# Rescheduling of the FFN pipeline across the vector, scalar and tensor engines, with a shared `prepare` stage run two batches ahead

A Trainium2 kernel in raw Bass, reviewed for correctness before it was run.

## The reference

~~~python
import numpy as np
import jax
import jax.numpy as jnp
def _softmax(x, axis=-1):
    return jax.nn.softmax(x, axis=axis)
def _gelu(x):
    return jax.nn.gelu(x, approximate=True)
def _silu(x):
    return jax.nn.silu(x)
def _sigmoid(x):
    return jax.nn.sigmoid(x)
def _layernorm(x, axis=-1, eps=1e-05):
    m = jnp.mean(x, axis=axis, keepdims=True)
    v = jnp.var(x, axis=axis, keepdims=True)
    return (x - m) / jnp.sqrt(v + eps)
def _scatter_add(tgt, idx, src, axis=0):
    return tgt.at[idx].add(src)
def _segment_sum(src, seg, n):
    return jax.ops.segment_sum(src, seg, n)
kernel_name = 'mk_hybrid_d1_jaxref_r8_5f7747'
def setup_inputs(seed: int=0):
    np.random.seed(seed)
    _w = jnp.asarray
    def _L0_attn_a_setup():
        import jax, jax.numpy as jnp
        import numpy as np
        HEADS = 16
        PHI = (1.0 + np.sqrt(5.0)) / 2.0
        def phi_bias(L):
            pos = jnp.arange(L, dtype=jnp.float32) * PHI % 1.0
            dist = jnp.abs(pos[:, None] - pos[None, :])
            return jnp.log(jnp.exp(-dist) + 1e-08)
        key = jax.random.key(seed)
        k1, k2, k3, k4 = jax.random.split(key, 4)
        B, L, D = (2, 256, 128)
        x = jax.random.normal(k1, (B, L, D), dtype=jnp.float32)
        w_qkv = jax.random.normal(k2, (D, 3 * D), dtype=jnp.float32) * D ** (-0.5)
        w_proj = jax.random.normal(k3, (D, D), dtype=jnp.float32) * D ** (-0.5)
        b_proj = jax.random.normal(k4, (D,), dtype=jnp.float32) * 0.01
        return {'x': x, 'w_qkv': w_qkv, 'w_proj': w_proj, 'b_proj': b_proj}
    _L0_attn_a_in = _L0_attn_a_setup()
    def _L0_attn_b_setup():
        import jax, jax.numpy as jnp
        import numpy as np
        import math
        B, N, DIM, H, DH, NNULL = (2, 256, 128, 16, 64, 2)
        SCALE = 8.0
        LN_EPS = 1e-05
        def _alibi_slopes(heads):
            start = 2.0 ** (-2.0 ** (-(math.log2(heads) - 3)))
            return np.array([start * start ** i for i in range(heads)], dtype=np.float32)
        def _l2norm(t):
            n = jnp.sqrt(jnp.sum(t * t, axis=-1, keepdims=True))
            return t / jnp.maximum(n, 1e-12)
        key = jax.random.key(seed)
        ks = jax.random.split(key, 6)
        inner = H * DH
        return {'x': jax.random.normal(ks[0], (B, N, DIM), dtype=jnp.float32), 'norm_g': jnp.ones((DIM,), jnp.float32), 'norm_b': jnp.zeros((DIM,), jnp.float32), 'Wq': jax.random.normal(ks[1], (DIM, inner), jnp.float32) * 0.02, 'Wkv': jax.random.normal(ks[2], (DIM, 2 * inner), jnp.float32) * 0.02, 'q_scale': jnp.ones((DH,), jnp.float32), 'k_scale': jnp.ones((DH,), jnp.float32), 'null_kv': jax.random.normal(ks[3], (H, 2 * NNULL, DH), jnp.float32), 'Wout': jax.random.normal(ks[4], (inner, DIM), jnp.float32) * 0.02}
    _L0_attn_b_in = _L0_attn_b_setup()
    def _L0_ffn_setup():
        import jax, jax.numpy as jnp
        import numpy as np
        B, S, H, F, E = (8, 256, 128, 512, 8)
        INIT_LAMBDA = 0.2
        key = jax.random.key(seed)
        ks = jax.random.split(key, 12)
        std = 0.02
        return {'hidden_states': jax.random.normal(ks[0], (B, S, H), jnp.float32), 'gate_w1': jax.random.normal(ks[1], (H, H), jnp.float32) * 0.01, 'gate_b1': jnp.zeros((H,), jnp.float32), 'gate_w2': jax.random.normal(ks[2], (E, H), jnp.float32) * 0.01, 'gate_b2': jnp.full((E,), INIT_LAMBDA, jnp.float32), 'W1': jax.random.normal(ks[3], (F, H), jnp.float32) * std, 'b1': jax.random.normal(ks[4], (F,), jnp.float32) * std, 'W2': jax.random.normal(ks[5], (H, F), jnp.float32) * std, 'b2': jax.random.normal(ks[6], (H,), jnp.float32) * std, 'TW1': jax.random.normal(ks[7], (E, F, H), jnp.float32) * std, 'Tb1': jax.random.normal(ks[8], (E, F), jnp.float32) * std, 'TW2': jax.random.normal(ks[9], (E, H, F), jnp.float32) * std, 'Tb2': jax.random.normal(ks[10], (E, H), jnp.float32) * std}
    _L0_ffn_in = _L0_ffn_setup()
    _d = {'L0_attn_a_x': _L0_attn_a_in['x'], 'L0_attn_a_w_qkv': _L0_attn_a_in['w_qkv'], 'L0_attn_a_w_proj': _L0_attn_a_in['w_proj'], 'L0_attn_a_b_proj': _L0_attn_a_in['b_proj'], 'L0_attn_b_norm_g': _L0_attn_b_in['norm_g'], 'L0_attn_b_norm_b': _L0_attn_b_in['norm_b'], 'L0_attn_b_Wq': _L0_attn_b_in['Wq'], 'L0_attn_b_Wkv': _L0_attn_b_in['Wkv'], 'L0_attn_b_q_scale': _L0_attn_b_in['q_scale'], 'L0_attn_b_k_scale': _L0_attn_b_in['k_scale'], 'L0_attn_b_null_kv': _L0_attn_b_in['null_kv'], 'L0_attn_b_Wout': _L0_attn_b_in['Wout'], 'L0_ffn_gate_w1': _L0_ffn_in['gate_w1'], 'L0_ffn_gate_b1': _L0_ffn_in['gate_b1'], 'L0_ffn_gate_w2': _L0_ffn_in['gate_w2'], 'L0_ffn_gate_b2': _L0_ffn_in['gate_b2'], 'L0_ffn_W1': _L0_ffn_in['W1'], 'L0_ffn_b1': _L0_ffn_in['b1'], 'L0_ffn_W2': _L0_ffn_in['W2'], 'L0_ffn_b2': _L0_ffn_in['b2'], 'L0_ffn_TW1': _L0_ffn_in['TW1'], 'L0_ffn_Tb1': _L0_ffn_in['Tb1'], 'L0_ffn_TW2': _L0_ffn_in['TW2'], 'L0_ffn_Tb2': _L0_ffn_in['Tb2']}
    _x0 = _d['L0_attn_a_x']
    _d['L0_attn_a_x'] = jax.random.normal(jax.random.fold_in(jax.random.key(seed), 1), (4, 1024, 128), dtype=_x0.dtype)
    del _x0
    return _d
def reference(L0_attn_a_x, L0_attn_a_w_qkv, L0_attn_a_w_proj, L0_attn_a_b_proj, L0_attn_b_norm_g, L0_attn_b_norm_b, L0_attn_b_Wq, L0_attn_b_Wkv, L0_attn_b_q_scale, L0_attn_b_k_scale, L0_attn_b_null_kv, L0_attn_b_Wout, L0_ffn_gate_w1, L0_ffn_gate_b1, L0_ffn_gate_w2, L0_ffn_gate_b2, L0_ffn_W1, L0_ffn_b1, L0_ffn_W2, L0_ffn_b2, L0_ffn_TW1, L0_ffn_Tb1, L0_ffn_TW2, L0_ffn_Tb2):
    def _L0_attn_a_ref(x, w_qkv, w_proj, b_proj):
        import jax, jax.numpy as jnp
        import numpy as np
        HEADS = 16
        PHI = (1.0 + np.sqrt(5.0)) / 2.0
        def phi_bias(L):
            pos = jnp.arange(L, dtype=jnp.float32) * PHI % 1.0
            dist = jnp.abs(pos[:, None] - pos[None, :])
            return jnp.log(jnp.exp(-dist) + 1e-08)
        B, L, D = x.shape
        H = HEADS
        Dh = D // H
        scale = Dh ** (-0.5)
        qkv = (x @ w_qkv).reshape(B, L, 3, H, Dh)
        q = jnp.transpose(qkv[:, :, 0], (0, 2, 1, 3))
        k = jnp.transpose(qkv[:, :, 1], (0, 2, 1, 3))
        v = jnp.transpose(qkv[:, :, 2], (0, 2, 1, 3))
        attn = jnp.einsum('bhid,bhjd->bhij', q, k) * scale
        attn = attn + phi_bias(L)[None, None]
        attn = jax.nn.softmax(attn, axis=-1)
        out = jnp.einsum('bhij,bhjd->bhid', attn, v)
        out = jnp.transpose(out, (0, 2, 1, 3)).reshape(B, L, D)
        return out @ w_proj + b_proj
    def _L0_attn_b_ref(x, norm_g, norm_b, Wq, Wkv, q_scale, k_scale, null_kv, Wout):
        import jax, jax.numpy as jnp
        import numpy as np
        import math
        B, N, DIM, H, DH, NNULL = (2, 256, 128, 16, 64, 2)
        SCALE = 8.0
        LN_EPS = 1e-05
        def _alibi_slopes(heads):
            start = 2.0 ** (-2.0 ** (-(math.log2(heads) - 3)))
            return np.array([start * start ** i for i in range(heads)], dtype=np.float32)
        def _l2norm(t):
            n = jnp.sqrt(jnp.sum(t * t, axis=-1, keepdims=True))
            return t / jnp.maximum(n, 1e-12)
        b, n, dim = x.shape
        h, dh, nn = (H, DH, NNULL)
        j = n + nn
        mu = jnp.mean(x, axis=-1, keepdims=True)
        var = jnp.mean((x - mu) ** 2, axis=-1, keepdims=True)
        xn = (x - mu) * jax.lax.rsqrt(var + LN_EPS) * norm_g + norm_b
        q = (xn @ Wq).reshape(b, n, h, dh).transpose(0, 2, 1, 3)
        kv = x @ Wkv
        k, v = jnp.split(kv, 2, axis=-1)
        k = k.reshape(b, n, h, dh).transpose(0, 2, 1, 3)
        v = v.reshape(b, n, h, dh).transpose(0, 2, 1, 3)
        null = null_kv.reshape(h, nn, 2, dh)
        nk = jnp.broadcast_to(null[:, :, 0, :][None], (b, h, nn, dh))
        nv = jnp.broadcast_to(null[:, :, 1, :][None], (b, h, nn, dh))
        k = jnp.concatenate([nk, k], axis=2)
        v = jnp.concatenate([nv, v], axis=2)
        q = _l2norm(q) * q_scale
        k = _l2norm(k) * k_scale
        sim = jnp.einsum('bhid,bhjd->bhij', q, k) * SCALE
        irow = jnp.arange(j - n, j)
        jcol = jnp.arange(j)
        bias = -jnp.abs(jcol[None, :] - irow[:, None]).astype(sim.dtype)
        slopes = jnp.asarray(_alibi_slopes(h))[:, None, None]
        sim = sim + slopes * bias
        causal = jnp.triu(jnp.ones((n, j), dtype=bool), k=j - n + 1)
        neg = jnp.finfo(sim.dtype).max
        sim = jnp.where(causal[None, None], -neg, sim)
        attn = jax.nn.softmax(sim, axis=-1)
        out = jnp.einsum('bhij,bhjd->bhid', attn, v)
        out = out.transpose(0, 2, 1, 3).reshape(b, n, h * dh)
        return out @ Wout
    def _L0_ffn_ref(hidden_states, gate_w1, gate_b1, gate_w2, gate_b2, W1, b1, W2, b2, TW1, Tb1, TW2, Tb2):
        import jax, jax.numpy as jnp
        import numpy as np
        B, S, H, F, E = (8, 256, 128, 512, 8)
        INIT_LAMBDA = 0.2
        x = hidden_states
        h = jax.nn.relu(jnp.einsum('bsh,oh->bso', x, gate_w1) + gate_b1)
        g = jnp.einsum('bso,eo->bse', h, gate_w2) + gate_b2
        g = g.mean(axis=1)
        mW1 = W1 + jnp.einsum('be,efh->bfh', g, TW1)
        mb1 = b1 + g @ Tb1
        mW2 = W2 + jnp.einsum('be,ehf->bhf', g, TW2)
        mb2 = b2 + g @ Tb2
        u = jax.nn.gelu(jnp.einsum('bsh,bfh->bsf', x, mW1) + mb1[:, None, :])
        out = jnp.einsum('bsf,bhf->bsh', u, mW2) + mb2[:, None, :]
        return out
    x = L0_attn_a_x
    x = x + _L0_attn_a_ref(_layernorm(x, axis=-1), L0_attn_a_w_qkv, L0_attn_a_w_proj, L0_attn_a_b_proj)
    x = x + _L0_ffn_ref(_layernorm(x, axis=-1), L0_ffn_gate_w1, L0_ffn_gate_b1, L0_ffn_gate_w2, L0_ffn_gate_b2, L0_ffn_W1, L0_ffn_b1, L0_ffn_W2, L0_ffn_b2, L0_ffn_TW1, L0_ffn_Tb1, L0_ffn_TW2, L0_ffn_Tb2)
    x = x + _L0_attn_b_ref(_layernorm(x, axis=-1), L0_attn_b_norm_g, L0_attn_b_norm_b, L0_attn_b_Wq, L0_attn_b_Wkv, L0_attn_b_q_scale, L0_attn_b_k_scale, L0_attn_b_null_kv, L0_attn_b_Wout)
    x = x + _L0_ffn_ref(_layernorm(x, axis=-1), L0_ffn_gate_w1, L0_ffn_gate_b1, L0_ffn_gate_w2, L0_ffn_gate_b2, L0_ffn_W1, L0_ffn_b1, L0_ffn_W2, L0_ffn_b2, L0_ffn_TW1, L0_ffn_Tb1, L0_ffn_TW2, L0_ffn_Tb2)
    return x
_drawn_inputs = setup_inputs
def setup_inputs(seed=0):
    import zlib
    import numpy as np
    out = dict(_drawn_inputs(seed))
    spreads = {'L0_attn_b_norm_g': (1.0, 0.6),
     'L0_attn_b_norm_b': (0.0, 0.8),
     'L0_attn_b_q_scale': (1.0, 0.6),
     'L0_attn_b_k_scale': (1.0, 0.6),
     'L0_ffn_gate_b1': (0.0, 0.8),
     'L0_ffn_gate_b2': (0.20000000298023224, 0.6)}
    factors = {'L0_attn_a_b_proj': 5.557,
     'L0_ffn_gate_w1': 8.0,
     'L0_ffn_gate_w2': 8.0,
     'L0_ffn_b1': 5.135,
     'L0_ffn_Tb1': 8.0,
     'L0_ffn_Tb2': 2.726}
    for name, (base, spread) in spreads.items():
        noise = np.random.default_rng([zlib.crc32(name.encode()), seed]).standard_normal(out[name].shape)
        drawn = base * np.exp(spread * noise) if base else spread * noise
        out[name] = jnp.asarray(drawn.astype(out[name].dtype))
    for name, factor in factors.items():
        out[name] = (out[name] * factor).astype(out[name].dtype)
    return out
~~~

## The kernel before

This version passed the check below.

Parts that the change does not touch are left out, as marked.

~~~python
from contextlib import ExitStack
import concourse.bass as bass
from concourse import mybir
F32 = mybir.dt.float32
F16 = mybir.dt.float16
BF16 = mybir.dt.bfloat16
ALU = mybir.AluOpType
ACT = mybir.ActivationFunctionType
AX = mybir.AxisListType
ds = bass.ds
P = 128
B, L, D = 4, 1024, 128
NT = L // P
HA, DA = 16, 8
HB, DB = 16, 64
NNULL = 2
FF, NE = 512, 8
FB = FF // P
EPS = 1e-5
A_QK = 6 * DA
A_M = A_QK
A_POS = A_M + 3
A_KPOS = A_POS + 3 * NT
A_ROWS = A_KPOS + 3 * NT
A_SPLIT_Q = [0, 0, 0, 1, 1, 2]
A_SPLIT_K = [0, 1, 2, 0, 1, 0]
def project_a(nc, t, d):
    with ExitStack() as c:
        def sb(n, s, dt): return c.enter_context(nc.sbuf_tensor(n, s, dt))
        def ps(n, s, dt): return c.enter_context(nc.psum_tensor(n, s, dt))
        def sem(n): return c.enter_context(nc.semaphore(n))
# ... lines 32 to 45 left out
        psV = ps("pa_psV", [P, L], F32)
        loaded, weights = sem("pa_loaded"), sem("pa_weights")
        var_ready, std_ready, xn_ready, psT_ready = sem("pa_var"), sem("pa_std"), sem("pa_xn"), sem("pa_psT")
        xnT_ready, qk_ready, v_ready = sem("pa_xnT"), sem("pa_qk"), sem("pa_v")
# ... lines 50 to 54 left out
        def _(sp):
            sp.dma_start(x[:], d["x_sorted"].rearrange("b (t p) e -> p b t e", p=P)).then_inc(loaded, 16)
            sp.dma_start(wqkv[:], d["w_qkv"]).then_inc(weights, 16)
            sp.dma_start(t["identf"][:], d["identf"]).then_inc(weights, 16)
# ... lines 59 to 67 left out
        def _(dve):
            v = nc.vector
            v.memset(t["v_a"][:, :, :, DA:DA + 1], 1.0)
            dve.wait_ge(loaded, 16)
            n_step = 3 + 2 * 4
            with dve.Fori(0, B) as b:
# ... lines 74 to 148 left out
FFN_LOADS = {"gate": ("gw1", "gb1", "gw2", "gb2row", "gb2col", "tb2", "b2", "ones"),
             "up": ("w1", "tb1", "b1", "tw1"), "down": ("w2", "tw2")}
def ffn_tiles(nc, c, name, project):
    def sb(n, s, dt): return c.enter_context(nc.sbuf_tensor(f"{name}_{n}", s, dt))
    t = {"tw1": sb("tw1", [P, NE, FF], F32), "tw2": sb("tw2", [P, NE, FF], F32),
# ... lines 154 to 156 left out
         "tb2": sb("tb2", [NE, D], F32), "b2": sb("b2", [1, D], F32), "ones": sb("ones", [1, P], F32)}
    if project:
        t.update({"wproj": sb("wproj", [P, D], F32), "bproj": sb("bproj", [P, D], F32),
                  "perm": sb("perm", [P, NT, L], BF16)})
# ... lines 161 to 180 left out
def ffn(nc, t, d, to, name, project):
    with ExitStack() as c:
        def sb(n, s, dt): return c.enter_context(nc.sbuf_tensor(f"{name}_{n}", s, dt))
        def ps(n, s, dt): return c.enter_context(nc.psum_tensor(f"{name}_{n}", s, dt))
        opart = sb("opart", [P, 3, NT, P], BF16) if project else None
        orest = sb("orest", [P, NT, P], F32) if project else None
        oT = sb("oT", [P, L], F32) if project else None
        stats, mv = sb("stats", [P, NT, 6], F32), sb("mv", [P, NT, 2], F32)
        var, std, rstd = (sb(n, [P, NT], F32) for n in ("var", "std", "rstd"))
# ... lines 190 to 200 left out
        mb1 = [sb(f"mb1{i}", [P, FB], F32) for i in range(2)]
        mb2 = [sb(f"mb2{i}", [P, D], F32) for i in range(2)]
        u = sb("u", [P, 2, FB, 512], F32)
        psT = ps("psT", [P, L], F32)
        psG = ps("psG", [P, L], F32)
        psU = [ps(f"psU{i}", [P, 512], F32) for i in range(2)]
        psD = [ps(f"psD{i}", [P, 512], F32) for i in range(2)]
        s = {n: c.enter_context(nc.semaphore(f"{name}_{n}")) for n in (
            "opart oT_turned oT_copied projected x_in var_ready std_ready xn_ready xn_turned xnT_copied gated relu "
            "hwide g_summed gcol_summed g_ready gcol_ready mb2_summed mw1_ready mb1_ready mw2_ready mb2_ready "
            "up gelu down x_done step stored proj_loaded gate_loaded up_loaded down_loaded").split()}
        def loaded(engine, what):
            names = ("wproj", "bproj", "perm", "x", "x", "x", "x") if what == "proj" else FFN_LOADS[what]
            if what != "proj" or project:
                engine.wait_ge(s[what + "_loaded"], 16 * len(names))
        with nc.Block() as block:
            @block.vector
            def _(dve):
                v = nc.vector
                st = Steps(s["step"], 0)
                def run(ins):
                    dve.wait_ge(s["step"], st.after(ins))
                def x_of(b):
                    return t["x"][:, b, :, :]
                def split_out(b):
                    if b >= B:
                        return
                    o = t["o_a"][:, :, b * HA:(b + 1) * HA, :].rearrange("p t h e -> p t (h e)")
                    if b:
                        dve.wait_ge(s["oT_turned"], b)
                    run(v.tensor_copy(opart[:, 0, :, :], o))
                    run(v.tensor_tensor(orest[:], o, opart[:, 0, :, :], ALU.subtract))
                    run(v.tensor_copy(opart[:, 1, :, :], orest[:]))
                    v.tensor_tensor(opart[:, 2, :, :], orest[:], opart[:, 1, :, :], ALU.subtract).then_inc(s["opart"], 1)
                    loaded(dve, "proj")
                    run(v.tensor_tensor(x_of(b), x_of(b), t["bproj"][:].unsqueeze(1).broadcast_to([P, NT, D]), ALU.add))
                def normalize(b):
                    if project:
                        dve.wait_ge(s["projected"], b + 1)
                        v.tensor_tensor(x_of(b), x_of(b), psG[:].rearrange("p (t e) -> p t e", e=D), ALU.add)\
                         .then_inc(s["x_in"], 1)
                        dve.wait_ge(s["x_in"], b + 1)
                    for i in range(NT):
                        ins = v.bn_stats(stats[:, i, :], t["x"][:, b, i, :])
                    run(ins)
# ... lines 246 to 257 left out
                    dve.wait_ge(s["xn_ready"], b + 1)
                def gate(b):
                    dve.wait_ge(s["relu"], 2 * b + 2)
                    run(v.tensor_tensor(hmean[:], hsum[:, 0:1], hsum[:, 1:2], ALU.add))
                    v.tensor_scalar(hwide[:], hmean[:].broadcast_to([P, P]), 1.0 / L, None, ALU.mult)\
                     .then_inc(s["hwide"], 1)
                    dve.wait_ge(s["g_summed"], b + 1)
                    v.tensor_tensor(g[:], psG[:, 0:NE], t["gb2row"][:], ALU.add).then_inc(s["g_ready"], 1)
                    dve.wait_ge(s["g_ready"], b + 1)
                def mix(dst, src, base, ready):
                    for e in range(NE):
                        ins = v.scalar_tensor_tensor(out=dst[:], in0=src[:, e, :], scalar=g[:, e:e + 1],
                                                     in1=(base if e == 0 else dst)[:], op0=ALU.mult, op1=ALU.add)
                        if e < NE - 1:
                            run(ins)
                    ins.then_inc(ready, 1)
                def weights(b):
                    if b >= 2:
                        dve.wait_ge(s["down"], 2 * b - 2)
                    mix(mw1[b % 2], t["tw1"], t["w1"], s["mw1_ready"])
                    run(v.tensor_tensor(gb[:], t["tb1"][:], g[:].unsqueeze(1).broadcast_to([P, FB, NE]), ALU.mult))
                    run(v.tensor_reduce(mb1[b % 2][:], gb[:], AX.X, ALU.add))
                    v.tensor_tensor(mb1[b % 2][:], mb1[b % 2][:], t["b1"][:], ALU.add).then_inc(s["mb1_ready"], 1)
                    mix(mw2[b % 2], t["tw2"], t["w2"], s["mw2_ready"])
                    dve.wait_ge(s["mb2_summed"], b + 1)
                    v.tensor_copy(mb2[b % 2][:], psG[:, 0:D]).then_inc(s["mb2_ready"], 1)
                    dve.wait_ge(s["mb2_ready"], b + 1)
                    run(v.tensor_tensor(x_of(b), x_of(b), mb2[b % 2][:].unsqueeze(1).broadcast_to([P, NT, D]), ALU.add))
                def add_down(b, j):
                    xh = t["x"][:, b, j * 4:j * 4 + 4, :]
                    dve.wait_ge(s["down"], 2 * b + j + 1)
                    v.tensor_tensor(xh, xh, psD[j][:].rearrange("p (t e) -> p t e", e=D), ALU.add).then_inc(s["x_done"], 1)
                if project:
                    split_out(0)
                normalize(0)
                loaded(dve, "gate")
                gate(0)
                loaded(dve, "up")
                loaded(dve, "down")
                if project:
                    split_out(1)
                weights(0)
                for b in range(B):
                    if b + 1 < B:
                        normalize(b + 1)
                        gate(b + 1)
                        if project:
                            split_out(b + 2)
                        weights(b + 1)
                    add_down(b, 0)
                    add_down(b, 1)
            @block.scalar
            def _(act):
                a = nc.scalar
                def copy_out(b):
                    act.wait_ge(s["oT_turned"], b + 1)
                    if b:
                        act.wait_ge(s["projected"], b)
                    a.activation(oT[:], psT[:], ACT.Copy).then_inc(s["oT_copied"], 1)
                def root(b):
                    act.wait_ge(s["var_ready"], b + 1)
                    a.activation(std[:], var[:], ACT.Sqrt).then_inc(s["std_ready"], 1)
                def copy_xn(b):
                    act.wait_ge(s["xn_turned"], b + 1)
                    if b >= 2:
                        act.wait_ge(s["up"], 8 * b - 8)
                    a.activation(xnT[b % 2][:], psT[:], ACT.Copy).then_inc(s["xnT_copied"], 1)
                def gate(b):
                    for j in range(2):
                        act.wait_ge(s["gated"], 2 * b + j + 1)
                        if b or j:
                            act.wait_ge(s["relu"], 2 * b + j)
                        if b and j == 0:
                            act.wait_ge(s["hwide"], b)
                        a.activation(hrelu[:], psG[:, j * 512:j * 512 + 512], ACT.Relu, bias=t["gb1"][:, 0:1],
                                     accum_out=hsum[:, j:j + 1]).then_inc(s["relu"], 1)
                    act.wait_ge(s["gcol_summed"], b + 1)
                    a.activation(gcol[:], psG[0:NE, 512:512 + P], ACT.Identity, bias=t["gb2col"][:, 0:1])\
                     .then_inc(s["gcol_ready"], 1)
                def gelu(b, j):
                    if j == 0:
                        act.wait_ge(s["mb1_ready"], b + 1)
                    if b:
                        act.wait_ge(s["down"], 2 * b - 1 + j)
                    for f in range(FB):
                        act.wait_ge(s["up"], 8 * b + 4 * j + f + 1)
                        a.activation(u[:, j, f, :], psU[f % 2][:], ACT.Gelu_apprx_tanh, bias=mb1[b % 2][:, f:f + 1])\
                         .then_inc(s["gelu"], 1)
                if project:
                    copy_out(0)
                root(0)
                copy_xn(0)
                loaded(act, "gate")
                gate(0)
                for b in range(B):
                    more = b + 1 < B
                    if more and project:
                        copy_out(b + 1)
                    if more and not project:
                        root(b + 1)
                    gelu(b, 0)
                    if more and project:
                        root(b + 1)
                    if more:
                        copy_xn(b + 1)
                    gelu(b, 1)
                    if more:
                        gate(b + 1)
            @block.tensor
            def _(pe):
                m = nc.tensor
                def turn_out(b):
                    pe.wait_ge(s["opart"], b + 1)
                    if b:
                        pe.wait_ge(s["xnT_copied"], b)
                    for j in range(2):
                        for i in range(NT):
                            for k in range(3):
                                ins = m.matmul(psT[:, j * 512:j * 512 + 512], opart[:, k, i, :],
                                               t["perm"][:, i, j * 512:j * 512 + 512],
                                               start=(i == k == 0), stop=(i == NT - 1 and k == 2))
                    ins.then_inc(s["oT_turned"], 1)
                def project_out(b):
                    pe.wait_ge(s["oT_copied"], b + 1)
                    if b:
                        pe.wait_ge(s["mb2_ready"], b)
                    for i in range(NT):
                        ins = m.matmul(psG[:, i * P:(i + 1) * P], oT[:, i * P:(i + 1) * P], t["wproj"][:],
                                       start=True, stop=True)
                    ins.then_inc(s["projected"], 1)
                def turn_xn(b):
                    pe.wait_ge(s["xn_ready"], b + 1)
                    if project:
                        pe.wait_ge(s["oT_copied"], b + 1)
                    elif b:
# ... lines 393 to 395 left out
                    ins.then_inc(s["xn_turned"], 1)
                def gate(b):
                    pe.wait_ge(s["xnT_copied"], b + 1)
                    if project:
                        pe.wait_ge(s["x_in"], b + 1)
                    if b:
                        pe.wait_ge(s["mb2_ready"], b)
                        pe.wait_ge(s["gcol_ready"], b)
                    for j in range(2):
                        m.matmul(psG[:, j * 512:j * 512 + 512], t["gw1"][:], xnT[b % 2][:, j * 512:j * 512 + 512],
                                 start=True, stop=True).then_inc(s["gated"], 1)
                def gates(b):
                    pe.wait_ge(s["relu"], 2 * b + 2)
                    pe.wait_ge(s["hwide"], b + 1)
                    m.matmul(psG[:, 0:NE], hwide[:], t["gw2"][:], start=True, stop=True).then_inc(s["g_summed"], 1)
                    m.matmul(psG[0:NE, 512:512 + P], t["gw2"][:], hwide[:], start=True, stop=True)\
                     .then_inc(s["gcol_summed"], 1)
                    pe.wait_ge(s["gcol_ready"], b + 1)
                    pe.wait_ge(s["g_ready"], b + 1)
                    m.matmul(psG[:, 0:D], gcol[:], t["tb2"][:], start=True, stop=False)
                    m.matmul(psG[:, 0:D], t["ones"][0:1, :], t["b2"][:], start=False, stop=True)\
                     .then_inc(s["mb2_summed"], 1)
                def up(b, j):
                    if j == 0:
                        pe.wait_ge(s["mw1_ready"], b + 1)
                    for f in range(FB):
                        n = 8 * b + 4 * j + f
                        if n >= 2:
                            pe.wait_ge(s["gelu"], n - 1)
                        m.matmul(psU[f % 2][:], mw1[b % 2][:, f * P:(f + 1) * P], xnT[b % 2][:, j * 512:j * 512 + 512],
                                 start=True, stop=True).then_inc(s["up"], 1)
                def down(b, j):
                    pe.wait_ge(s["gelu"], 8 * b + 4 * j + 4)
                    if j == 0:
                        pe.wait_ge(s["mw2_ready"], b + 1)
                    if b:
                        pe.wait_ge(s["x_done"], 2 * b - 1 + j)
                    for i in range(4):
                        for f in range(FB):
                            ins = m.matmul(psD[j][:, i * P:(i + 1) * P], u[:, j, f, i * P:(i + 1) * P],
                                           mw2[b % 2][:, f * P:(f + 1) * P], start=(f == 0), stop=(f == FB - 1))
                    ins.then_inc(s["down"], 1)
                if project:
                    loaded(pe, "proj")
                    turn_out(0)
                    project_out(0)
                turn_xn(0)
                loaded(pe, "gate")
                gate(0)
                gates(0)
                for b in range(B):
                    more = b + 1 < B
                    if more and project:
                        turn_out(b + 1)
                        project_out(b + 1)
                    up(b, 0)
                    if more:
                        turn_xn(b + 1)
                    up(b, 1)
                    if more:
                        gate(b + 1)
                    down(b, 0)
                    if more:
                        gates(b + 1)
                    down(b, 1)
            @block.sync
            def _(sp):
                if project:
                    for b in range(B):
                        sp.dma_start(t["x"][:, b], d["x"][b].rearrange("(t p) e -> p t e", p=P)).then_inc(s["proj_loaded"], 16)
                        if b == 0:
                            for n in ("bproj", "perm", "wproj"):
                                of = d[n].broadcast_to([P, D]) if n == "bproj" else d[n]
                                sp.dma_start(t[n][:], of).then_inc(s["proj_loaded"], 16)
                for what, names in FFN_LOADS.items():
                    for n in names:
                        of = d[n].broadcast_to([P, NE]) if n == "gb2row" else d[n]
                        sp.dma_start(t[n][:], of).then_inc(s[what + "_loaded"], 16)
                for b in range(B):
                    sp.wait_ge(s["x_done"], 2 * b + 2)
                    sp.dma_start(to[b].rearrange("(t p) e -> p t e", p=P), t["x"][:, b, :, :]).then_inc(s["stored"], 16)
                sp.wait_ge(s["stored"], 16 * B)
def attend_a(nc, t, d, g):
    NPAIR = HA
    NLOAD = 12 * 16
    NCONST = 4
    AHEAD = 6
    LAST = NT - 1 - AHEAD // 2
    TURN = LAST + 2
    VW = 32
    def events(i):
        out = []
        for kb in range(NT):
            ahead = 1 if kb <= LAST else 2
            if i + ahead < NPAIR:
                out += [(kb, "max", j) for j in range(2)]
            if kb == 3 and i > 0:
                out.append((kb, "out", 0))
            if kb == TURN and i + 1 < NPAIR:
                out.append((kb, "turn", 0))
        return out
# ... lines 497 to 505 left out
    with ExitStack() as c:
        def sb(n, s, dt): return c.enter_context(nc.sbuf_tensor(n, s, dt))
        def ps(n, s, dt): return c.enter_context(nc.psum_tensor(n, s, dt))
        def sem(n): return c.enter_context(nc.semaphore(n))
# ... lines 510 to 523 left out
        psO = ps("aa_psO", [P, 512], F32)
        (consts, loaded, s_ready, exp_done, near_done, pv_done, use_ready, use_done, m_split, m_loaded,
         v_zeroed, m_zeroed, v_staged, oT_ready, inverted) = (t["sems_a"][n] for n in A_SEMS)
        block = c.enter_context(nc.Block())
        @block.sync
        def _(sp):
            def load(b):
                for i in range(6):
                    for side, to, of in ((0, q, A_SPLIT_Q[i]), (1, k, A_SPLIT_K[i])):
                        src = d["parts"][ds(g * 4 + b * 2 + side, 1), of, :, :].rearrange("o (h e) q -> e (o h) q", e=DA)
                        sp.dma_start(to[i * DA:(i + 1) * DA, b * HA:(b + 1) * HA, :], src).then_inc(loaded, 16)
            load(0)
            sp.dma_start(k[A_M:A_ROWS], d["a_krows"].unsqueeze(1).broadcast_to([A_ROWS - A_M, 2 * HA, L]))\
# ... lines 537 to 540 left out
            sp.dma_start(t["identb"][:], d["identb"]).then_inc(consts, 16)
            sp.wait_ge(loaded, NLOAD)
            load(1)
            for p in range(NPAIR):
# ... lines 545 to 548 left out
                sp.wait_ge(m_loaded, 48 * p + 48)
            sp.wait_ge(loaded, 2 * NLOAD)
        @block.gpsimd
        def _(pool):
# ... lines 553 to 559 left out
            def pair(i, odd):
                for kb in range(NT):
                    pool.wait_ge(exp_done, (i * NT + kb) * 4 + 3 + kb // (NT // 2))
                    p = prob[:, kb % 4, :, kb * P:(kb + 1) * P]
                    nc.gpsimd.tensor_tensor(p, p, near[:, kb, :].unsqueeze(1).broadcast_to([P, 2, P]), ALU.mult)\
                      .then_inc(near_done, 1)
                    if kb == 3 and i < NPAIR - 1:
                        stage(i + 1, 1 - odd)
            stage(0, 0)
# ... lines 569 to 572 left out
        def _(act):
# ... lines 574 to 579 left out
            def pair(i, odd):
                for kb in range(NT):
                    at = i * NT + kb
                    for h in range(2):
                        for half in range(2):
                            act.wait_ge(s_ready, at * 4 + 2 * h + half + 1)
                            if h == half == 0 and at >= 4:
                                act.wait_ge(pv_done, at - 3)
                            nc.scalar.activation(prob[:, kb % 4, h, half * 512:half * 512 + 512],
                                                 psS[(at * 4 + 2 * h + half) % 3][:],
                                                 ACT.Exp).then_inc(exp_done, 1)
                    if kb == 1 and i > 0:
                        take_out(i - 1, 1 - odd)
            for i in range(NPAIR):
# ... lines 594 to 596 left out
        def _(dve):
            v = nc.vector
            def maximum(p, tile, r, which):
                dve.wait_ge(use_ready, r + 1)
                if tile == 0 and p > 0:
                    dve.wait_ge(m_split, 4 * p)
                v.tensor_reduce(mx[:, tile:tile + 1], psM[which][:], AX.X, ALU.max,
# ... lines 604 to 613 left out
            def take_turned(p):
# ... lines 615 to 618 left out
                v.tensor_copy(mT[:], psM[which][0:3 * 2 * NT, 0:P // 2].bitcast(BF16)).then_inc(use_done, 1)
            def normalize(i, r, which):
                o = psM[which][:, 0:4 * P].rearrange("p (c g e) -> p c g e", c=NT // 2, e=VW)
                dve.wait_ge(use_ready, r + 1)
# ... lines 623 to 631 left out
            def pair(i, odd):
                for kb, kind, tile in events(i):
                    r, which = use(i, kb, kind, tile)
                    if kind == "max" and kb <= LAST:
                        maximum(i + 1, AHEAD + 2 * kb + tile, r, which)
                        if kb == LAST and tile == 1:
                            split(i + 1, r)
                    elif kind == "max":
# ... lines 640 to 642 left out
                    else:
                        normalize(i - 1, r, which)
            v.memset(mparts[:], 0.0).then_inc(m_zeroed, 1)
            dve.wait_ge(m_zeroed, 1)
# ... lines 647 to 652 left out
            for i in range(NPAIR):
                pair(i, i % 2)
            normalize(NPAIR - 1, start[NPAIR], start[NPAIR] % 2)
        @block.tensor
        def _(pe):
# ... lines 658 to 673 left out
            def max_scores(p, tile, r, which):
                if tile == 0:
                    pe.wait_ge(loaded, NLOAD * (p // (HA // 2) + 1))
                if r >= 2:
                    pe.wait_ge(use_done, r - 1)
# ... lines 679 to 684 left out
            def turn_max(p):
# ... lines 686 to 688 left out
                mm.transpose(psM[which][:, 0:P // 2].bitcast(BF16),
                             mparts[:].rearrange("p s t -> p (s t)"), t["identb"][:]).then_inc(use_ready, 1)
            def turn_out(i, r, which):
                pe.wait_ge(oT_ready, i + 1)
                pe.wait_ge(use_done, r - 1)
# ... lines 694 to 712 left out
            def pair(i, odd):
                these = events(i)
                for kb in range(NT):
                    todo = [e for e in these if e[0] == kb]
                    steps = scores(i, kb)
                    for n in range(2):
                        next(steps)
                        for e in todo[n:] if n else todo[:1]:
                            r, which = use(i, *e)
                            if e[1] == "max" and kb <= LAST:
                                max_scores(i + 1, AHEAD + 2 * kb + e[2], r, which)
                            elif e[1] == "max":
# ... lines 725 to 727 left out
                            else:
                                turn_out(i - 1, r, which)
                    if kb >= 2:
                        values(i, kb - 2, odd)
# ... lines 732 to 741 left out
            values(NPAIR - 1, NT - 1, 1)
            turn_out(NPAIR - 1, start[NPAIR], start[NPAIR] % 2)
A_SEMS = ("consts loaded s_ready exp_done near_done pv_done use_ready use_done m_split m_loaded v_zeroed "
          "m_zeroed v_staged oT_ready inverted").split()
def attention_a(nc, t, d):
    with ExitStack() as c:
        t["sems_a"] = {n: c.enter_context(nc.semaphore("aa_" + n)) for n in A_SEMS}
# ... lines 749 to 751 left out
HALF = HB // 2
B_BIAS = 3
B_BLOCK = 3 * NT
B_M = DB + B_BIAS + B_BLOCK
B_ROWS = B_M + 3
UNITS = NT * (NT + 1) // 2 * P // 512
BLOCKS = [(q, kb) for q in range(NT) for kb in range(q + 1)]
MAX_TILES = [[(7, 0)], [(6, 0)], [(5, 0)], [(4, 0)], [(3, 0), (2, 512)], [(1, 0), (0, 256)]]
USES = len(MAX_TILES) + 1
NULL_COL = 512
T_P1, T_P1B, T_P2, T_M = 0, 32, 64, 96
RING = 6
LAG = 3
LO_POOL = (0, 1, 5, 7)
B_SEMS = ("rows proj q_sq k_sq summed rooted rn q_normed k_normed q_scaled q_hi k_hi v_hi "
# ... lines 767 to 769 left out
def tiles_b(nc, c):
    def sb(n, s, dt): return c.enter_context(nc.sbuf_tensor("tb_" + n, s, dt))
    return {
# ... lines 773 to 785 left out
        "norm_sems": {n: c.enter_context(nc.semaphore("bn_" + n)) for n in ("dve", "var", "std", "pe", "pad")},
        "sems": {n: c.enter_context(nc.semaphore("b_" + n)) for n in B_SEMS},
    }
def load_b(nc, t, d):
    s = t["norm_sems"]
    with ExitStack() as c:
        def sb(n, s, dt): return c.enter_context(nc.sbuf_tensor("lb_" + n, s, dt))
# ... lines 793 to 795 left out
        sq = sb("sq", [P, HB, NNULL], F32)
        root = sb("root", [P, HB, NNULL], F32)
        halves = sb("halves", [P, P], F32)
        nv = sb("nv", [T_M, HB, DB + 1], F32)
        nvp = sb("nvp", [T_M, HB, DB + 1], F16)
        diag = sb("diag", [T_M, NT], F32)
        psN = c.enter_context(nc.psum_tensor("lb_psN", [P, 512], F32))
        landed, step, rooted, summed = (c.enter_context(nc.semaphore("lb_" + n)) for n in ("landed", "step", "root", "sum"))
# ... lines 804 to 826 left out
        def _(act):
            act.wait_ge(summed, 1)
            nc.scalar.activation(root[:], psN[:, 0:HB * NNULL].rearrange("p (h n) -> p h n", n=NNULL), ACT.Sqrt)\
              .then_inc(rooted, 1)
        @block.vector
        def _(dve):
# ... lines 833 to 847 left out
            dve.wait_ge(rooted, 1)
            run(v.tensor_scalar(root[:], root[:], 1e-12, None, ALU.max))
            run(v.reciprocal(root[:], root[:]))
            run(v.tensor_tensor(nk[:], nk[:], root[:], ALU.mult))
            run(v.tensor_copy(t["null_a"][:], nk[:]))
            run(v.tensor_tensor(t["null_b"][0:DB], nk[0:DB], t["null_a"][0:DB], ALU.subtract))
def norm_b(nc, t, b):
    s = t["norm_sems"]
    with ExitStack() as c:
        def sb(n, s, dt): return c.enter_context(nc.sbuf_tensor("nb_" + n, s, dt))
# ... lines 858 to 860 left out
        psT = [c.enter_context(nc.psum_tensor(f"nb_psT{i}", [P, L], F32)) for i in range(2)]
# ... lines 862 to 891 left out
def project_b(nc, t, d, hf):
    s = t["sems"]
    W = HALF * DB
    with ExitStack() as c:
        def sb(n, s, dt): return c.enter_context(nc.sbuf_tensor("pb_" + n, s, dt))
        sq = sb("sq", [P, 2, 2, HALF, DB], F32)
        ss = sb("ss", [P, 2, 2, HALF], F32)
        root = sb("root", [P, 2, 2, HALF], F32)
        rn = sb("rn", [P, 2, 2, HALF], F32)
        qn = sb("qn", [P, 2, HALF, DB], F32)
# ... lines 902 to 905 left out
        ps = [[c.enter_context(nc.psum_tensor(f"pb_ps{n}{i}", [P, HALF, DB], F32)) for i in range(2)] for n in "qkv"]
        psX = [c.enter_context(nc.psum_tensor(f"pb_psX{i}", [P, HALF, P], F16)) for i in range(2)]
        with nc.Block() as block:
# ... lines 909 to 923 left out
            def _(pe):
                m = nc.tensor
                for i in range(NT + 2):
                    if i < NT:
                        for j, (x, w, done) in enumerate((("xqT", "wq", "q_normed"), ("xlT", "wk", "k_normed"),
# ... lines 929 to 931 left out
                            m.matmul(ps[j][i % 2][:].rearrange("p h e -> p (h e)"), t[x][:, i * P:(i + 1) * P],
                                     t[w][:, ds(hf * W, W)], start=True, stop=True).then_inc(s["proj"], 1)
                    if i >= 2:
                        k = i - 2
# ... lines 936 to 949 left out
            def _(act):
                a = nc.scalar
                for i in range(NT + 2):
                    if i < NT:
                        for j, name in enumerate(("q_sq", "k_sq")):
                            act.wait_ge(s["proj"], i * 3 + j + 1)
                            if i >= 2:
                                act.wait_ge(s["summed"], (i - 2) * 2 + j + 1)
                            a.activation(sq[:, i % 2, j], ps[j][i % 2][:], ACT.Square).then_inc(s[name], 1)
                        act.wait_ge(s["proj"], i * 3 + 3)
                        a.activation(t["v1"][:, i, :, 0:DB], ps[2][i % 2][:], ACT.Copy).then_inc(s["v_hi"], 1)
                    if 1 <= i <= NT:
# ... lines 962 to 970 left out
                    if i < NT:
                        act.wait_ge(s["summed"], i * 2 + 2)
                        a.activation(root[:, i % 2], ss[:, i % 2], ACT.Sqrt).then_inc(s["rooted"], 1)
                    if i >= 2:
                        k = i - 2
# ... lines 976 to 995 left out
            def _(dve):
                v = nc.vector
                for i in range(NT + 2):
# ... lines 999 to 1011 left out
                    if i < NT:
                        dve.wait_ge(s["rooted"], i + 1)
                        v.tensor_scalar(root[:, i % 2], root[:, i % 2], 1e-12, None, ALU.max).then_inc(s["rn"], 1)
                        dve.wait_ge(s["rn"], i * 2 + 1)
                        v.reciprocal(rn[:, i % 2], root[:, i % 2]).then_inc(s["rn"], 1)
                        dve.wait_ge(s["rn"], i * 2 + 2)
                        for j, (to, name) in enumerate(((qn, "q_normed"), (kn, "k_normed"))):
                            if j == 0 and i >= 2:
                                dve.wait_ge(s["q_scaled"], i - 1)
                            if j == 1 and i >= 2:
                                dve.wait_ge(s["k_lo"], i - 1)
                            v.tensor_tensor(to[:, i % 2], ps[j][i % 2][:],
# ... lines 1024 to 1030 left out
def attend_b(nc, t):
    s = t["sems"]
    with ExitStack() as c:
        def sb(n, s, dt): return c.enter_context(nc.sbuf_tensor("ab_" + n, s, dt))
        def ps(n, s, dt): return c.enter_context(nc.psum_tensor("ab_" + n, s, dt))
# ... lines 1036 to 1051 left out
        LO_DVE = [u for u in range(UNITS) if u not in LO_POOL]
# ... lines 1053 to 1056 left out
        SPLIT = 2
        EARLY = {6: [0], 7: [1], 8: [2]}
        LATE = {0: [3, 4], 1: [5], 5: [6]}
# ... lines 1060 to 1063 left out
        with nc.Block() as block:
            @block.tensor
            def _(pe):
# ... lines 1067 to 1069 left out
                def scores(n, par, u):
# ... lines 1071 to 1074 left out
                    S = psS[(par + u) % 2]
# ... lines 1076 to 1084 left out
                def max_tile(n, par, k):
                    M = psM[(par + k) % 2]
# ... lines 1087 to 1107 left out
                def values(n, par, u):
# ... lines 1109 to 1122 left out
                    for i, (q, kb) in enumerate(BLOCKS[4 * u:4 * u + 4]):
# ... lines 1124 to 1128 left out
                        ins = m.matmul(out, lo[:, r, cols], v1, start=False, stop=(q == kb), skip_group_check=True)
                        if q == kb and q % 4 == 3:
                            ins.then_inc(s["o_ready"], 1)
                    if u == UNITS - 1:
# ... lines 1133 to 1219 left out
            def _(dve):
                v = nc.vector
                def max_tile(n, par, k):
                    M = psM[(par + k) % 2]
# ... lines 1224 to 1269 left out
def out_b(nc, t, hf, b):
    s = t["sems"]
    C = HALF * DB // P
    with ExitStack() as c:
        oT = c.enter_context(nc.sbuf_tensor("ob_oT", [P, 2, C * P], F32))
        psT = [c.enter_context(nc.psum_tensor(f"ob_psT{i}", [P, C * P], F32)) for i in range(2)]
        psX = [c.enter_context(nc.psum_tensor(f"ob_psX{i}", [P, P], F32)) for i in range(2)]
# ... lines 1277 to 1317 left out
def attention_b(nc, t, d):
    with nc.Fori(0, B) as b:
        norm_b(nc, t, b)
        with nc.Fori(0, 2) as hf:
            project_b(nc, t, d, hf)
            with nc.sbuf_tensor("o_b", [P, NT, HALF * DB], F32) as o_b:
# ... lines 1324 to 1327 left out
def hybrid_layer(nc, d):
    def sb(c, n, s, dt): return c.enter_context(nc.sbuf_tensor(n, s, dt))
    d["parts"] = nc.dram_tensor("parts", (2 * B, 3, P, L), BF16, kind="Internal").ap()
    d["mid"] = nc.dram_tensor("mid", (B, L, D), F32, kind="Internal").ap()
# ... lines 1332 to 1447 left out
def kernel(**inputs):
# ... lines 1449 to 1462 left out
    d = {n: nc.dram_tensor(f"in_{n}_dram", v.shape, mybir.dt.from_np(v.dtype), kind="ExternalInput").ap()
         for n, v in arrays.items()}
    d["out"] = nc.dram_tensor("out_0_dram", (B, L, D), F32, kind="ExternalOutput").ap()
# ... lines 1466 to 1469 left out
~~~

## The change

The change restructures `ffn` so that the front of each batch (splitting and projecting the attention output, then the layer norm) becomes a `prepare` stage run two batches ahead of the down projection. The gate of the next batch moves in front of the current batch's GELU work, so that its mixed weights are ready before the next up projection. The `mb2` copy out of `psG` moves earlier in `weights`, which frees that PSUM tile sooner. `turn_out` and `project_out` are placed around the two `down` calls to fill the tensor engine.

~~~diff
--- before.py
+++ after.py
@@ -222,10 +222,8 @@
                     dve.wait_ge(s["step"], st.after(ins))
                 def x_of(b):
                     return t["x"][:, b, :, :]
                 def split_out(b):
-                    if b >= B:
-                        return
                     o = t["o_a"][:, :, b * HA:(b + 1) * HA, :].rearrange("p t h e -> p t (h e)")
                     if b:
                         dve.wait_ge(s["oT_turned"], b)
                     run(v.tensor_copy(opart[:, 0, :, :], o))
@@ -274,37 +272,37 @@
                 def weights(b):
                     if b >= 2:
                         dve.wait_ge(s["down"], 2 * b - 2)
                     mix(mw1[b % 2], t["tw1"], t["w1"], s["mw1_ready"])
+                    dve.wait_ge(s["mb2_summed"], b + 1)
+                    v.tensor_copy(mb2[b % 2][:], psG[:, 0:D]).then_inc(s["mb2_ready"], 1)
                     run(v.tensor_tensor(gb[:], t["tb1"][:], g[:].unsqueeze(1).broadcast_to([P, FB, NE]), ALU.mult))
                     run(v.tensor_reduce(mb1[b % 2][:], gb[:], AX.X, ALU.add))
                     v.tensor_tensor(mb1[b % 2][:], mb1[b % 2][:], t["b1"][:], ALU.add).then_inc(s["mb1_ready"], 1)
                     mix(mw2[b % 2], t["tw2"], t["w2"], s["mw2_ready"])
-                    dve.wait_ge(s["mb2_summed"], b + 1)
-                    v.tensor_copy(mb2[b % 2][:], psG[:, 0:D]).then_inc(s["mb2_ready"], 1)
                     dve.wait_ge(s["mb2_ready"], b + 1)
                     run(v.tensor_tensor(x_of(b), x_of(b), mb2[b % 2][:].unsqueeze(1).broadcast_to([P, NT, D]), ALU.add))
                 def add_down(b, j):
                     xh = t["x"][:, b, j * 4:j * 4 + 4, :]
                     dve.wait_ge(s["down"], 2 * b + j + 1)
                     v.tensor_tensor(xh, xh, psD[j][:].rearrange("p (t e) -> p t e", e=D), ALU.add).then_inc(s["x_done"], 1)
-                if project:
-                    split_out(0)
-                normalize(0)
+                def prepare(b):
+                    if b < B:
+                        if project:
+                            split_out(b)
+                        normalize(b)
+                prepare(0)
                 loaded(dve, "gate")
                 gate(0)
                 loaded(dve, "up")
                 loaded(dve, "down")
-                if project:
-                    split_out(1)
                 weights(0)
+                prepare(1)
                 for b in range(B):
                     if b + 1 < B:
-                        normalize(b + 1)
                         gate(b + 1)
-                        if project:
-                            split_out(b + 2)
                         weights(b + 1)
+                        prepare(b + 2)
                     add_down(b, 0)
                     add_down(b, 1)
             @block.scalar
             def _(act):
@@ -342,28 +340,25 @@
                     for f in range(FB):
                         act.wait_ge(s["up"], 8 * b + 4 * j + f + 1)
                         a.activation(u[:, j, f, :], psU[f % 2][:], ACT.Gelu_apprx_tanh, bias=mb1[b % 2][:, f:f + 1])\
                          .then_inc(s["gelu"], 1)
-                if project:
-                    copy_out(0)
-                root(0)
+                def prepare(b):
+                    if b < B:
+                        if project:
+                            copy_out(b)
+                        root(b)
+                prepare(0)
                 copy_xn(0)
                 loaded(act, "gate")
                 gate(0)
+                prepare(1)
                 for b in range(B):
-                    more = b + 1 < B
-                    if more and project:
-                        copy_out(b + 1)
-                    if more and not project:
-                        root(b + 1)
+                    if b + 1 < B:
+                        copy_xn(b + 1)
+                        gate(b + 1)
                     gelu(b, 0)
-                    if more and project:
-                        root(b + 1)
-                    if more:
-                        copy_xn(b + 1)
                     gelu(b, 1)
-                    if more:
-                        gate(b + 1)
+                    prepare(b + 2)
             @block.tensor
             def _(pe):
                 m = nc.tensor
                 def turn_out(b):
@@ -434,31 +429,33 @@
                         for f in range(FB):
                             ins = m.matmul(psD[j][:, i * P:(i + 1) * P], u[:, j, f, i * P:(i + 1) * P],
                                            mw2[b % 2][:, f * P:(f + 1) * P], start=(f == 0), stop=(f == FB - 1))
                     ins.then_inc(s["down"], 1)
-                if project:
-                    loaded(pe, "proj")
-                    turn_out(0)
-                    project_out(0)
+                def prepare(b):
+                    if project and b < B:
+                        turn_out(b)
+                        project_out(b)
+                loaded(pe, "proj")
+                prepare(0)
                 turn_xn(0)
                 loaded(pe, "gate")
                 gate(0)
                 gates(0)
+                prepare(1)
                 for b in range(B):
-                    more = b + 1 < B
-                    if more and project:
-                        turn_out(b + 1)
-                        project_out(b + 1)
+                    if b + 1 < B:
+                        turn_xn(b + 1)
+                        gate(b + 1)
                     up(b, 0)
-                    if more:
-                        turn_xn(b + 1)
+                    if b + 1 < B:
+                        gates(b + 1)
                     up(b, 1)
-                    if more:
-                        gate(b + 1)
                     down(b, 0)
-                    if more:
-                        gates(b + 1)
+                    if project and b + 2 < B:
+                        turn_out(b + 2)
                     down(b, 1)
+                    if project and b + 2 < B:
+                        project_out(b + 2)
             @block.sync
             def _(sp):
                 if project:
                     for b in range(B):
~~~

## The check

The check is the build for the chip, then a run in the instruction-level simulator with its race detector on. The run must end, and the outputs must be finite and agree with the reference within bounds. The ways it can end:

A. it passes
B. a data race: two accesses to the same memory (SBUF, PSUM or DRAM) that nothing orders, a PSUM bank conflict among them
C. a semaphore race: a wait that different increments can meet, or an increment or clear that is not ordered with a wait and can change what the wait sees
D. deadlock or hang: instructions wait on each other for ever, whether the build finds the cycle, the simulator stops, or the run times out
E. NaN or inf turns up in an output or on the way
F. wrong values: finite, but they differ from the reference by more than the check allows
G. a read of memory that was never written or still holds another tile's data, or an access out of bounds
H. the build refuses the kernel: no space, an operand or instruction that the hardware rules do not allow, or a check of the builder such as low-precision accumulation
I. the chip stops the program with an error

## The review, before the run

The arithmetic of each stage is unchanged. What changed is the order within each engine's stream, so the main risk is that the three in-order streams no longer fit together. `ffn` with `project` set is traced here with B = 4.

**Prologue**
- PE runs `turn_out(0)`, `project_out(0)`, `turn_xn(0)`, `gate(0)`, `gates(0)`, then `prepare(1)`.
- ACT runs `copy_out(0)`, `root(0)`, `copy_xn(0)`, `gate(0)`, then `copy_out(1)`, `root(1)`.
- DVE runs `split_out(0)`, `normalize(0)`, `gate(0)`, `weights(0)`, `split_out(1)`, `normalize(1)`.
- `project_out(1)` waits for `mb2_ready` ≥ 1, which `weights(0)` gives. `normalize(1)` waits for `projected` ≥ 2, which PE gives. This part closes.

**Loop, trip b = 0**
- PE: `turn_xn(1)`, `gate(1)`, `up(0, 0)`, `gates(1)`, `up(0, 1)`, and so on.
- ACT: `copy_xn(1)`, `gate(1)`, `gelu(0, 0)`, and so on.
- DVE: `gate(1)`, `weights(1)`, `prepare(2)`, and so on.

ACT's `gate(1)` does its two Relu activations, which take `relu` to 4. It then executes `act.wait_ge(s["gcol_summed"], b + 1)` with b = 1, so it needs `gcol_summed` ≥ 2. Only the second matmul of PE's `gates(1)` supplies that count, and it comes after all of `up(0, 0)` in PE's stream.

`up(0, 0)` has four matmuls into two `psU` tiles. For f = 0 and 1, n is below 2 and there is no wait. For f = 2, n = 2, and `pe.wait_ge(s["gelu"], n - 1)` needs `gelu` ≥ 1. The first `gelu` increment is in ACT's `gelu(0, 0)`, which follows `gate(1)` in ACT's stream.

- PE is at f = 2 with `gelu` = 0 and needs 1.
- ACT is in `gate(1)` with `gcol_summed` = 1 and needs 2.
- DVE has signalled `hwide` = 2 and waits in `gate(1)` for `g_summed` ≥ 2, which also comes from `gates(1)`.
- SP waits for `x_done` ≥ 2.

No engine can advance. The earlier schedule avoided this because ACT ran both `gelu` halves before `gate(b + 1)`, and PE ran both `up` halves before `gates(b + 1)`. TensorE may pull weight loads ahead, but the Trainium skill (TensorE: Matmul & The Clock Gate) says matmuls stay in program order, so `gates(1)` cannot overtake the blocked `up`.

**Checked and found safe up to that point**
- `psG`: `project_out(1)` and `gate(1)` wait for `mb2_ready` ≥ 1, which the moved copy still increments once per batch. `gate(1)` also waits for `x_in` ≥ 2 and `gcol_ready` ≥ 1.
- `psT`: `turn_out(1)` waits for `xnT_copied` ≥ 1, and `turn_xn(1)` waits for `oT_copied` ≥ 2.
- `opart`: `split_out(1)` waits for `oT_turned` ≥ 1. The dropped guard is replaced by `if b < B` in `prepare`.
- `oT`: `copy_out(1)` waits for `projected` ≥ 1.
- `xnT`: `copy_xn(1)` writes the second buffer; from b = 2 it waits for `up` ≥ 8b − 8.
- `mb2`: its one increment per `weights` still precedes the wait before the add into `x`.
- `hwide`: DVE rewrites it in `gate(1)` after waiting for `mb2_summed` ≥ 1, which is later than PE's reads in `gates(0)`.
- `loaded(pe, "proj")` without `project` does nothing, as `loaded` tests for it.
- PSUM tiles, shapes and dtypes are untouched: `psT`, `psG`, two `psU` and two `psD` fill eight banks.

On later trips the `prepare(b + 2)` chain would close. `split_out` precedes `turn_out`, then `copy_out` after `gelu(b, 1)`, then `project_out` after `down(b, 1)`.

The place that deserves the least trust is ACT's `gate(b + 1)` before `gelu(b, 0)`, set against PE's `gates(b + 1)` after `up(b, 0)`. With only two `psU` tiles, four `up` matmuls cannot finish without a GELU.

Chances: A 2%, B 1%, C 1%, D 94%, E 0.5%, F 0.5%, G 0.5%, H 0.25%, I 0.25%.

Forecast: D

## The result

The version deadlocked.

~~~text
DeadlockException: Deadlock detected!
simulate(): machine quiescent with 26 timeline(s) still parked — deadlock:
  core 0 I-6524: parked on SemWait { wait: SyncWait { sync_type: semaphore, id: 143, ant_name: Some("f1_g_summed"), wait_mode: sem_ge_imm, wait_value: Some(2), wait_reg: None }, receive_overhead_ns: 7 }
  core 0 I-6526: parked on DeviceAcquire { device: Engine { engine: DVE, component: WAIT_STAGE }, role: OTHER, parts: DeviceParts { mask: 65535, mode: 0 } }
  core 0 I-6528: parked on DeviceAcquire { device: Engine { engine: DVE, component: WAIT_STAGE }, role: OTHER, parts: DeviceParts { mask: 65535, mode: 0 } }
  core 0 I-6530: parked on DeviceAcquire { device: Engine { engine: DVE, component: WAIT_STAGE }, role: OTHER, parts: DeviceParts { mask: 65535, mode: 0 } }
  core 0 I-6532: parked on DeviceAcquire { device: Engine { engine: DVE, component: WAIT_STAGE }, role: OTHER, parts: DeviceParts { mask: 65535, mode: 0 } }
  core 0 I-6534: parked on DeviceAcquire { device: Engine { engine: DVE, component: WAIT_STAGE }, role: OTHER, parts: DeviceParts { mask: 65535, mode: 0 } }
  core 0 I-6536: parked on DeviceAcquire { device: Engine { engine: DVE, component: WAIT_STAGE }, role: OTHER, parts: DeviceParts { mask: 65535, mode: 0 } }
  core 0 I-6538: parked on DeviceAcquire { device: Engine { engine: DVE, component: WAIT_STAGE }, role: OTHER, parts: DeviceParts { mask: 65535, mode: 0 } }
  core 0 I-6540: parked on DeviceAcquire { device: Engine { engine: DVE, component: WAIT_STAGE }, role: OTHER, parts: DeviceParts { mask: 65535, mode: 0 } }
  core 0 I-6547: parked on DeviceAcquire { device: Engine { engine: DVE, component: ISSUE_QUEUE }, role: OTHER, parts: DeviceParts { mask: 65535, mode: 0 } }
  core 0 I-6801: parked on SemWait { wait: SyncWait { sync_type: semaphore, id: 144, ant_name: Some("f1_gcol_summed"), wait_mode: sem_ge_imm, wait_value: Some(2), wait_reg: None }, receive_overhead_ns: 8 }
  core 0 I-6803: parked on DeviceAcquire { device: Engine { engine: Activation, component: WAIT_STAGE }, role: OTHER, parts: DeviceParts { mask: 65535, mode: 0 } }
  core 0 I-7074: parked on DeviceAcquire { device: Engine { engine: PE, component: WAIT_STAGE }, role: OTHER, parts: DeviceParts { mask: 65535, mode: 0 } }
  core 0 I-7074: parked on SemWait { wait: SyncWait { sync_type: semaphore, id: 153, ant_name: Some("f1_gelu"), wait_mode: sem_ge_imm, wait_value: Some(1), wait_reg: None }, receive_overhead_ns: 29 }
  core 0 I-7076: parked on DeviceAcquire { device: Engine { engine: PE, c
~~~

## The repair

A later version passed the same check. Against the failing version:

~~~diff
--- before.py
+++ after.py
@@ -323,18 +323,19 @@
                 def gate(b):
                     for j in range(2):
                         act.wait_ge(s["gated"], 2 * b + j + 1)
                         if b or j:
                             act.wait_ge(s["relu"], 2 * b + j)
                         if b and j == 0:
                             act.wait_ge(s["hwide"], b)
                         a.activation(hrelu[:], psG[:, j * 512:j * 512 + 512], ACT.Relu, bias=t["gb1"][:, 0:1],
                                      accum_out=hsum[:, j:j + 1]).then_inc(s["relu"], 1)
+                def gates(b):
                     act.wait_ge(s["gcol_summed"], b + 1)
                     a.activation(gcol[:], psG[0:NE, 512:512 + P], ACT.Identity, bias=t["gb2col"][:, 0:1])\
                      .then_inc(s["gcol_ready"], 1)
                 def gelu(b, j):
                     if j == 0:
                         act.wait_ge(s["mb1_ready"], b + 1)
                     if b:
                         act.wait_ge(s["down"], 2 * b - 1 + j)
                     for f in range(FB):
@@ -344,24 +345,27 @@
                 def prepare(b):
                     if b < B:
                         if project:
                             copy_out(b)
                         root(b)
                 prepare(0)
                 copy_xn(0)
                 loaded(act, "gate")
                 gate(0)
+                gates(0)
                 prepare(1)
                 for b in range(B):
                     if b + 1 < B:
                         copy_xn(b + 1)
                         gate(b + 1)
                     gelu(b, 0)
+                    if b + 1 < B:
+                        gates(b + 1)
                     gelu(b, 1)
                     prepare(b + 2)
             @block.tensor
             def _(pe):
                 m = nc.tensor
                 def turn_out(b):
                     pe.wait_ge(s["opart"], b + 1)
                     if b:
                         pe.wait_ge(s["xnT_copied"], b)
~~~

## Which parts matter

Each of these was run through the same check:

- only the part of the repair at lines 332 to 332 (from `act.wait_ge(s["gcol_summed"], b + 1)`) of the failing version: deadlocked, as before
- the repair without its part at lines 353 to 353 (from `prepare(1)`) of the failing version: deadlocked, as before
- the repair without its part at lines 359 to 359 (from `gelu(b, 1)`) of the failing version: deadlocked, as before

## Why

**The fault.** In the failing version, ACT's `gate` holds two different things. First come two Relu activations, which need PE's `gate`, an earlier `relu` count (all but the very first Relu) and, from b = 1 on, an `hwide` count; these counts are met here. Then comes `act.wait_ge(s["gcol_summed"], b + 1)`, which needs PE's `gates`. The change put the whole of ACT's `gate(b + 1)` before `gelu(b, 0)`, while PE issues `gates(b + 1)` only after `up(b, 0)`.

**Code order on trip b = 0.**
- ACT: `copy_xn(1)`, the two Relus of `gate(1)`, the `gcol_summed` wait, then `gelu(0, 0)`.
- PE: `turn_xn(1)`, `gate(1)`, the four matmuls of `up(0, 0)`, then `gates(1)`.
- DVE: `gate(1)`, then `weights(1)`.

**Arithmetic.** PE's wait in `up` is guarded by `n >= 2`, with n = 8b + 4j + f. In `up(0, 0)`, f = 0 and f = 1 pass. At f = 2, n = 2 and `pe.wait_ge(s["gelu"], n - 1)` needs 1. ACT makes the first `gelu` increment in `gelu(0, 0)`, behind its own `gcol_summed` wait. That wait has b = 1 and needs 2. The second increment is in PE's `gates(1)`, behind the blocked matmul. So PE waits for ACT and ACT waits for PE.

**The message.** It shows exactly these waits: `f1_gelu` with `wait_value: Some(1)` and `f1_gcol_summed` with `wait_value: Some(2)`. The parked `f1_g_summed` wait for 2 is DVE's, in its `gate(1)`. DVE is held up by the cycle but is not part of it. The other entries shown are parked on the wait stages or issue queue of the same three engines; the list is cut off.

**The repair.** `def gates(b):` splits ACT's `gate` before the `gcol_summed` wait. `gates(0)` is called after `gate(0)`, and `gates(b + 1)` between `gelu(b, 0)` and `gelu(b, 1)`. ACT now reaches `gelu(0, 0)` after the Relus alone. Its `mb1_ready` wait was met by `weights(0)`. PE's f = 2 and f = 3 are released, `gates(1)` raises `gcol_summed` to 2, and ACT answers with `gcol_ready`. Both streams now go through the first half, then the gate sums, then the second half. This removes the cycle itself; no wait is dropped.

**Which parts matter.** Both calls are needed, and the `def` alone is not enough, since each partial run still deadlocked; the calls without the `def` were not run. Their messages are not printed, so the places below are by reading:
- With only the `def`, nothing on ACT increments `gcol_ready`, and PE's `gates(0)` waits for 1.
- Without the call to `gates(0)`, PE stops at that same wait.
- Without the call in the loop, `gcol_ready` stays at 1 and PE's `gates(1)` waits for 2.

**What is not at fault.** The repair leaves in place the moved `mb2` copy, the new `prepare` functions, and the placing of `turn_out` and `project_out` around the `down` calls. The repaired version passes with them.

**Not settled.** The code that calls `ffn` is left out, so nothing printed says whether `f1` has `project` set. The cycle does not need it, as `gate`, `gates`, `up` and `gelu` are ordered alike in both cases. Moving PE's `gates(b + 1)` ahead of `up(b, 0)` might also break the cycle; not run.

## On a chip

It would hang a chip too, because the waits are real semaphore waits, and the instructions that would satisfy them stand behind the waits themselves. The Trainium skill (Debugging Trainium Hangs) names an unsatisfiable set of semaphore waits as a cause of kernel hangs, and the code's order on ACT and PE gives such a set. No chip run is shown.

## The review in hindsight

The review was right, and the three semaphore waits printed by the tool have the values it predicted: `gelu` 1, `gcol_summed` 2 and `g_summed` 2.

The deciding step was to treat ACT's `gate` as more than its Relu work and to follow its last wait to its producer: "Only the second matmul of PE's `gates(1)` supplies that count, and it comes after all of `up(0, 0)` in PE's stream." It then put numbers into `pe.wait_ge(s["gelu"], n - 1)` and found that only f = 0 and f = 1 of `up(0, 0)` pass unaided.

It also compared the old order, where ACT ran both `gelu` halves before `gate(b + 1)` and PE ran both `up` halves before `gates(b + 1)`. That explains why the same functions passed before.

Its statement that the later `prepare(b + 2)` chain would close fits the repaired version, which keeps that chain and passes.

## What to carry to other kernels

When a change reorders calls in the streams of several in-order engines, open each helper and list every wait inside it. A helper that consumes two stages of another engine's work cannot be moved as if it needed only the first. For each moved wait, find the increment that meets it and check what stands before that increment in its own engine's stream, counting how many steps a two-tile buffer allows before its producer must stop. When splitting such a helper, check that both halves are called wherever the whole was, here in the prologue and in the loop: each partial repair here still deadlocked.
